# A change to a kernel

A Trainium2 kernel in raw Bass. Each change is traced through the code before it is run; then its result is given, and at the end why.

## The inputs

From the reference program:

~~~python
kernel_name = 'mk_perceiver_d1_seqx_r2_a6c956'
~~~

The reference program's inputs, by name, type and shape:

~~~text
x: float32 [8, 64, 512]
ctx_1024: float32 [8, 1601, 512]
L0_xattn_Wq: float32 [512, 512]
L0_xattn_bq: float32 [512]
L0_xattn_Wk: float32 [512, 512]
L0_xattn_bk: float32 [512]
L0_xattn_Wv: float32 [512, 512]
L0_xattn_bv: float32 [512]
L0_xattn_ln_gamma: float32 [512]
L0_xattn_ln_beta: float32 [512]
L0_attn_q_weight: float32 [512, 16, 32]
L0_attn_v_weight: float32 [512, 16, 32]
L0_attn_out_w: float32 [512, 512]
L0_attn_out_b: float32 [512]
L0_ffn_w_q: float32 [512, 512]
L0_ffn_w_k: float32 [512, 512]
L0_ffn_w_gate: float32 [512, 64]
L0_ffn_value_experts: float32 [8, 8, 512, 64]
L0_ffn_output_experts: float32 [8, 8, 64, 512]
~~~

## The kernel

This version passes the check below. Parts that the changes do not touch are left out, as marked.

~~~python
from contextlib import ExitStack
from math import sqrt
import concourse.bass as bass
from concourse import mybir
F32 = mybir.dt.float32
F32R = mybir.dt.float32r
BF16 = mybir.dt.bfloat16
ALU = mybir.AluOpType
ACT = mybir.ActivationFunctionType
AX_X = mybir.AxisListType.X
P = 128
MASKED = -1e30
LN_EPS = 1e-5
def perceiver_block(nc, a, out):
    B, S, D = a["x"].shape
    T = a["ctx_1024"].shape[1]
    N = B * S
    KC = D // P
    NT = N // P
# ... lines 20 to 22 left out
    NSLOT = CH * ROWS + 1
    H1 = 16
    D1 = D // H1
    H2 = 8
    D2 = D // H2
    NE = 8
    NG = S // 16
    INV1 = 1.0 / sqrt(D1)
    SCALE2 = float(D2) ** -0.5
    NADD = NSLOT - 1
    SUMMED = [ROWS * c + ROWS - 1 for c in range(CH)] + [NADD]
    assert (N, D, KC, NT, CH, NG) == (512, 512, 4, 4, 3, 4) and 0 < REM < P
    with ExitStack() as ctx:
        def sb(name, shape, dt=F32):
            return ctx.enter_context(nc.sbuf_tensor(name, shape, dt))
        def sem(name):
            return ctx.enter_context(nc.semaphore(name))
        raw = sb("raw", [P, NSLOT, D])
        hi = sb("hi", [P, NSLOT, D], F32R)
        lo = sb("lo", [P, NSLOT, D], F32R)
        xres = sb("xres", [P, NT, D])
        xn = sb("xn", [P, NT, D])
        qT = sb("qT", [P, KC, N])
        g32 = sb("g32", [P, KC, D])
        mb = sb("mb", [P, KC, D])
        wk = sb("wk", [P, KC, D])
        kv = sb("kv", [P, B, D])
        sx = sb("sx", [P, B, D])
        wvh = sb("wvh", [P, KC, D], F32R)
        wvl = sb("wvl", [P, KC, D], F32R)
# ... lines 53 to 59 stand in the diff
        identb = sb("identb", [P, P], BF16)
        headmask = sb("headmask", [P, P])
        samepos = sb("samepos", [P, P])
        sqb = sb("sqb", [P, NG, H1])
# ... lines 64 to 70 stand in the diff
        mv = sb("mv", [P, NT, 2])
        vareps = sb("vareps", [P, NT])
        rstd = sb("rstd", [P, NT])
        negmax = sb("negmax", [P, 2, 4])
        rz = sb("rz", [P, 2, 4])
# ... lines 76 to 86 stand in the diff
        wg_lo = lo[:, 8, :].rearrange("p (k n) -> p k n", n=P)
        sxf = sx[:, :, :].rearrange("p b d -> p (b d)")
        vv = sxf[:, 0:NG * H1 * (D1 + 1)].rearrange("p (g h e) -> p g h e", g=NG, h=H1)
# ... lines 90 to 97 left out
        gmax = sb("gmax", [P, NT * H2])
        acc = ctx.enter_context(nc.psum_tensor("acc", [P, 3, 512], F32))
        mir = ctx.enter_context(nc.psum_tensor("mir", [P, 3, 512], F32))
        bank = [acc[:, n, :] for n in range(3)] + [mir[:, n, :] for n in range(3)] + [
# ... lines 102 to 108 stand in the diff
        s_stats, s_aggr, s_var, s_rstd, s_norm = (
            [sem(f"{s}{n}") for n in range(4)] for s in ("s_stats", "s_aggr", "s_var", "s_rstd", "s_norm"))
        xT_mm, xT_hi, xT_lo = sem("xT_mm"), sem("xT_hi"), sem("xT_lo")
# ... lines 112 to 122 stand in the diff
        d_mm, d_exp, d_kept, sqb_mm, sqb_done, sv_mm, sv_rz, sv_done = (
            sem(s) for s in ("d_mm", "d_exp", "d_kept", "sqb_mm", "sqb_done", "sv_mm", "sv_rz", "sv_done"))
        lg_mm, mx_done, nm_done, e_done, eT_mm, eT_done, pv_mm, rz_done, pv_done = (
            sem(s) for s in ("lg_mm", "mx_done", "nm_done", "e_done", "eT_mm", "eT_done", "pv_mm", "rz_done", "pv_done"))
# ... lines 127 to 133 left out
        W_Q1, W_OUT, W_Q2, W_K2, W_VE, W_OE = 0, 1, 2, 3, 4, 4 + NE
        w_fixed = [a["qw"], a["owT"], a["wq2"], a["wk2"]]
        def blocks(w):
            return w.rearrange("(k p) n -> p k n", p=P)
        def half(h):
            return slice(4 * h, 4 * h + 4)
# ... lines 140 to 143 left out
        def last_block(t):
            return t[:, 15 * P:16 * P]
# ... lines 146 to 152 stand in the diff
            pe.matmul(dst, wh, xh, start=first, stop=False)
            pe.matmul(dst, wh, xl, start=False, stop=False)
            return pe.matmul(dst, wl, xh, start=False, stop=last)
        @block.sync
        def _(sp):
# ... lines 158 to 173 left out
            def next_ctx(b, c):
                sp.wait_ge(ctx_sum, b * NADD + (SUMMED[c] - NADD))
                load_ctx(b, c)
            next_ctx(1, 0)
# ... lines 178 to 209 stand in the diff
            sp.wait_ge(w_lo, 3)
            sp.dma_start(raw[:, half(0), :], blocks(a["wq2"])).then_inc(ld_w[0], 16)
            sp.wait_ge(w_lo, 4)
            sp.dma_start(raw[:, half(1), :], blocks(a["wk2"])).then_inc(ld_w[1], 16)
# ... lines 214 to 230 left out
        def _(pool):
            pool.memset(ident[:, :], 0.0).then_inc(consts, 1)
            pool.memset(identb[:, :], 0.0).then_inc(consts, 1)
            pool.memset(headmask[:, :], 1.0).then_inc(consts, 1)
# ... lines 235 to 240 stand in the diff
            for e in range(NE):
                pool.memset(tie4[:, :, e], float(NE - e)).then_inc(consts, 1)
            pool.wait_ge(consts, 8 + NE)
            for m in (ident, identb):
# ... lines 245 to 252 left out
            def rstd_of(n, i):
                pool.wait_ge(s_var[n], i + 1)
                pool.tensor_tensor(rstd[:, i:i + 1], vareps[:, i:i + 1], expo[:, 0:1], ALU.pow).then_inc(s_rstd[n], 1)
# ... lines 256 to 273 left out
            def masks():
# ... lines 275 to 289 left out
                pool.affine_select(out=cz[:, :, 0, :], in_=cz[:, :, 0, :], compare_op=ALU.is_ge, fill=MASKED, base=S - 1,
                                   pattern=[[0, 4], [0, S]], channel_multiplier=-1).then_inc(bfconst, 1)
            sums(0, True)
# ... lines 293 to 325 stand in the diff
            pool.wait_ge(sv_mm, H1 // 2)
            pool.memset(vals[:, :, :, :], 0.0).then_inc(v_zero, 1)
            pool.wait_ge(v_zero, 1)
            pool.memset(vals[:, :, :, D2:D2 + 1], 1.0).then_inc(v_zero, 1)
            def add_values(e):
                for i in range(NT):
                    pool.wait_ge(v_gated, e * NT + i + 1)
                    v = vals[:, i, :, 0:D2]
                    pool.tensor_tensor(v, v, tmp[:, i % 2, :].rearrange("p (h k) -> p h k", k=D2), ALU.add).then_inc(v_added, 1)
            with pool.Fori(0, NE) as e:
                add_values(e)
        @block.scalar
# ... lines 338 to 344 stand in the diff
                act.wait_ge(ld_ctx[c], b * 16 + 16)
                if not first:
                    act.wait_ge(gram_mm, b * 4 + c - 3)
                act.activation(hi[0:k, r, :], raw[0:k, r, :], ACT.Copy).then_inc(ctx_hi, 1)
            def cross_rows(b, first):
                act.wait_ge(gram_mm, b * 4 + 4)
                if not first:
                    act.wait_ge(mir_mm, b)
# ... lines 353 to 358 stand in the diff
                    act.wait_ge(gt_mm, b)
                act.activation(upper(g32f, 5 * P), acc[:, :, 0:3 * P], ACT.Copy).then_inc(g_up, 1)
                act.activation(last_block(g32f), acc[:, 2, 3 * P:4 * P], ACT.Copy).then_inc(g_up, 1)
            def gh_high(b, first):
                if first:
                    act.wait_ge(q_mm, KC)
                else:
                    act.wait_ge(m_mm, b * 4)
                    act.wait_ge(gl_done, b * 3)
                act.wait_ge(g_add, b * 5 + 5)
                act.wait_ge(gt_mm, b + 1)
                act.activation(lower(ghf), mir[:, 0:2, :].rearrange("p m n -> p (m n)")[:, 0:6 * P].rearrange("p (m n) -> p m n", m=3),
# ... lines 371 to 378 stand in the diff
                ctx_high(0, c, True)
            act.wait_ge(ld_wq, 16)
            act.activation(wvh[:, :, :], mb[:, :, :], ACT.Copy).then_inc(w_hi, 1)
            xT_high(0)
# ... lines 383 to 388 left out
            with act.Fori(1, B - 1) as b:
# ... lines 390 to 393 left out
                m_copy(b - 1)
                gh_high(b, False)
# ... lines 396 to 426 stand in the diff
                act.wait_ge(d_mm, h // 2 + 1)
                if h >= 8:
                    act.wait_ge(sv_mm, h // 2 - 3)
                for g in range(NG):
                    cols = slice(g * P, (g + 1) * P)
# ... lines 432 to 487 left out
        def _(pe):
            def value_query_products():
                pe.wait_ge(ld_qv, 32)
                pe.wait_ge(q_done, KC)
                for c in range(KC):
                    for k in range(KC):
                        cols = slice(c * P, (c + 1) * P)
                        mm = pe.matmul(bank[7][:, cols], kv[:, k, cols], kv[:, 4 + k, cols], start=(k == 0), stop=(k == KC - 1))
                mm.then_inc(c_mm, 1)
            def transposes(n):
                for i in range(NT):
                    pe.wait_ge(s_norm[(None, 2, 3)[n]], i + 1)
                    for k in range(KC):
                        mm = pe.transpose(bank[k][:, i * P:(i + 1) * P], xn[:, i, k * P:(k + 1) * P], ident[:, :])
                        if i == NT - 1:
                            mm.then_inc(xT_mm, 1)
# ... lines 504 to 513 left out
            def first_queries(part):
# ... lines 515 to 517 left out
                for c in (2 * part, 2 * part + 1):
                    if part:
                        pe.wait_ge(q_done, c - 1)
                    for k in range(KC):
                        cols = slice(c * P, (c + 1) * P)
                        mm = three(pe, bank[6 + c % 2][:, :], wvh[:, k, cols], wvl[:, k, cols], gh[:, k, :], gl[:, k, :],
                                   k == 0, k == KC - 1)
                    mm.then_inc(q_mm, 1)
            def project(wh, wl, banks, n):
# ... lines 527 to 533 stand in the diff
                    mm.then_inc(q_mm, 1)
            def gram(b, first):
                for c in range(CH + 1):
                    if first and c >= 2:
                        first_transposes(c - 2)
                    r, kk = chunk(c)
                    pe.wait_ge(ctx_lo, b * 4 + c + 1)
                    for t in range(r.start, r.stop):
                        start, stop = t == 0, t == NSLOT - 1
                        if start and not first:
                            pe.wait_ge(g_add, b * 5)
                        block = [slice(m * P, (m + 1) * P) for m in range(KC)]
                        hb = hi[0:kk, t, :].rearrange("p (j n) -> p j n", n=P)
                        lb = lo[0:kk, t, :].rearrange("p (j n) -> p j n", n=P)
                        w = hi[0:kk, t, block[0]]
                        pe.matmul(acc[:, 0, 0:3 * P], w, hb[:, 0:3, :], start=start, stop=False, skip_group_check=True)
                        pe.matmul(acc[:, 0, P:3 * P], w, lb[:, 1:3, :], start=False, stop=stop, skip_group_check=True)
                        pe.matmul(mir[:, 2, 0:2 * P], w, lb[:, 0:4:3, :], start=start, stop=stop, skip_group_check=True)
                        w = hi[0:kk, t, block[1]]
                        pe.matmul(acc[:, 1, 0:3 * P], w, hb[:, 1:4, :], start=start, stop=False, skip_group_check=True)
                        pe.matmul(acc[:, 1, P:3 * P], w, lb[:, 2:4, :], start=False, stop=stop, skip_group_check=True)
                        pe.matmul(mir[:, 2, 2 * P:4 * P], w, lb[:, 0:2, :], start=False, stop=stop, skip_group_check=True)
                        w = hi[0:kk, t, block[2]]
                        pe.matmul(acc[:, 2, 0:2 * P], w, hb[:, 2:4, :], start=start, stop=stop, skip_group_check=True)
                        if start and not first:
                            pe.wait_ge(gl_done, b * 3 - 2)
                        pe.matmul(mir[:, 0, :], w, lb, start=start, stop=stop, skip_group_check=True)
                        w = hi[0:kk, t, block[3]]
                        pe.matmul(acc[:, 2, 2 * P:4 * P], w, hb[:, 0:4:3, :], start=False, stop=stop, skip_group_check=True)
                        mm = pe.matmul(mir[:, 1, :], w, lb, start=start, stop=stop, skip_group_check=True)
                    mm.then_inc(gram_mm, 1)
            def mirror(b):
                pe.wait_ge(cr_act, b * 2 + 2)
                pe.wait_ge(cr_dve, b + 1)
                c2, c3 = cross[:, 0, :], cross[:, 1, :]
                blk = lambda row, n: row[:, n * P:(n + 1) * P]
                c01 = cross[:, 2, :]
                for m, row in enumerate(((blk(c01, 0), blk(c01, 2), blk(c2, 0)),
                                         (blk(c01, 3), blk(c2, 1), blk(c3, 1)),
                                         (blk(c2, 2), blk(c3, 2), blk(c01, 1), blk(c3, 3)))):
                    for n, src in enumerate(row):
                        mm = pe.transpose(mir[:, m, n * P:(n + 1) * P], src, ident[:, :])
                mm.then_inc(mir_mm, 1)
            def g_transposes(b):
                pe.wait_ge(g_add, b * 5 + 5)
# ... lines 579 to 611 stand in the diff
            first_queries(1)
            value_query_products()
# ... lines 614 to 676 stand in the diff
                heads = (2 * p, 2 * p + 1)
                c = p // 2
                if p == 0:
# ... lines 680 to 685 stand in the diff
                    j = slice(D1 * (h % 4), D1 * (h % 4) + D1)
                    pe.matmul(bank[h % 4][:, :], neghalf[j, :], wvh[j, c, :], start=True, stop=False)
                for h in heads:
                    j = slice(D1 * (h % 4), D1 * (h % 4) + D1)
                    pe.matmul(bank[h % 4][:, :], neghalf[j, :], wvl[j, c, :], start=False, stop=False)
                for g in range(NG):
                    cols = slice(g * P, (g + 1) * P)
# ... lines 693 to 734 left out
            for i in range(NT):
                for k in range(KC):
# ... lines 737 to 739 left out
                    rows = slice(i * P, (i + 1) * P)
# ... lines 741 to 759 left out
            def logits_2(u):
# ... lines 761 to 768 left out
                for n in range(4):
                    h = 2 * n + hh
                    j, c, rows = slice(D2 * (h % 2), D2 * (h % 2) + D2), h // 2, slice(i * P, (i + 1) * P)
# ... lines 772 to 778 left out
            def value_products(e, slot, first):
                pe.wait_ge(w_lo, e + 7)
                for i in range(NT):
# ... lines 782 to 785 left out
                    for k in range(KC):
                        rows = slice(i * P, (i + 1) * P)
# ... lines 788 to 810 left out
            def output_products(e, slot, bh, bl, first, last, between=lambda: None):
                pe.wait_ge(w_lo, e + (7 + NE))
                for i in range(NT):
                    if i == 2:
                        between()
                    for k in range(KC):
                        if i == 0:
                            pe.wait_ge(oT_lo, e * 4 + k + 1)
                        rows = slice(i * P, (i + 1) * P)
# ... lines 820 to 835 left out
        def _(dve):
# ... lines 837 to 843 left out
            def norm_back(n, i):
                src = xn if n == 1 else xres
                dve.wait_ge(s_rstd[n], i + 1)
                dve.tensor_scalar(xn[:, i, :], src[:, i, :], mv[:, i, 0:1], rstd[:, i:i + 1],
# ... lines 848 to 854 stand in the diff
                dve.tensor_scalar(qT[:, k, :], bank[6 + k % 2][:, :], bq[:, k:k + 1], INV1, ALU.add, ALU.mult).then_inc(q_done, 1)
            def ctx_low(b, c):
# ... lines 857 to 880 left out
            def gl_low(b):
                dve.wait_ge(gh_done, b * 3 + 1)
                dve.tensor_tensor(lower(glf), mir[:, 0:2, :].rearrange("p m n -> p (m n)")[:, 0:6 * P].rearrange("p (m n) -> p m n", m=3),
                                  lower(ghf).bitcast(F32), ALU.subtract).then_inc(gl_done, 1)
                dve.wait_ge(g_add, b * 5 + 5)
                dve.wait_ge(gh_done, b * 3 + 3)
                dve.tensor_tensor(upper(glf, 5 * P), upper(g32f, 5 * P), upper(ghf, 5 * P).bitcast(F32), ALU.subtract).then_inc(gl_done, 1)
# ... lines 888 to 894 stand in the diff
            ctx_low(0, 0)
            ctx_low(0, 1)
# ... lines 897 to 919 left out
            dve.wait_ge(consts, 12 + NE)
# ... lines 921 to 926 stand in the diff
                cross_copy(b, False)
                ctx_low(b + 1, 0)
                sum_copy(b)
                g_sums(b, False)
                gl_low(b)
# ... lines 932 to 1000 stand in the diff
                dve.wait_ge(bfconst, 2 * (P // 16) - 1)
                e = kv[:, h % 8, :].rearrange("p (g n) -> p g n", n=P)
                dve.scalar_tensor_tensor(out=e, in0=e, scalar=1.0, in1=samepos[:, :].unsqueeze(1).broadcast_to([P, NG, P]),
                                         op0=ALU.min, op1=ALU.mult).then_inc(d_kept, 1)
# ... lines 1005 to 1156 left out
    D = x.shape[-1]
# ... lines 1158 to 1179 left out
~~~

## The check

Each version is built for the chip and then run in the instruction-level simulator with its race detector on. The run must end, and the outputs must be finite and agree with the reference within bounds. A version can fail by a data race, a semaphore race, a deadlock, NaN or inf, wrong values, a read of memory that it has not written, or a refusal by the build. The simulator fills memory that was never written with NaN and refuses most reads of bytes that still belong to an earlier tile.

## Change 1, to the kernel above

~~~diff
--- before.py
+++ after.py
@@ -53,7 +53,6 @@
         gh = sb("gh", [P, KC, D], F32R)
         gl = sb("gl", [P, KC, D], F32R)
         par = sb("par", [P, 3, D])
-        bv8 = sb("bv8", [B, D])
         psum_tmp = sb("psum_tmp", [P, D])
         bq = sb("bq", [P, KC])
         ident = sb("ident", [P, P])
@@ -64,7 +63,13 @@
         causal = sb("causal", [P, 4 * P], BF16)
         neghalf = sb("neghalf", [P, P], F32R)
         cb = sb("cb", [P, KC, P])
-        scol = sb("scol", [P, KC, B])
+        scol = sb("scol", [P, KC, 4 * B])
+        scol_h = sb("scol_h", [P, KC, 4 * B], F32R)
+        scol_l = sb("scol_l", [P, KC, 4 * B], F32R)
+        halves = sb("halves", [P, 48])
+        hm4 = sb("hm4", [64, 4])
+        which = sb("which", [64, 16])
+        batch_of = sb("batch_of", [64, B])
         ones = sb("ones", [P, 1])
         expo = sb("expo", [P, NT])
         stats = sb("stats", [P, NT, 6])
@@ -76,11 +81,9 @@
         gamma, beta, out_b = par[:, 0, :], par[:, 1, :], par[:, 2, :]
         cross = par
         g32f, ghf, glf = (t[:, :, :].rearrange("p k n -> p (k n)") for t in (g32, gh, gl))
-        a2 = sx[0:2, :, :]
-        b2 = raw[0:2, 4:12, :]
+        left, right, srow = raw[0:64, 12, :], raw[0:64, 11, :], raw[:, 10, :]
         wv_raw = sx[:, 4:8, :]
-        rk = raw[0:B, 12, :]
-        rv = psum_tmp[0:B, :]
+        z = sx[:, 0:4, :]
         tmp = raw[:, 9:11, :]
         wg_raw = raw[:, 8, :].rearrange("p (k n) -> p k n", n=P)
         wg_hi = hi[:, 8, :].rearrange("p (k n) -> p k n", n=P)
@@ -102,7 +105,7 @@
             ctx.enter_context(nc.psum_tensor(f"bank{n}", [P, 512], F32)) for n in (6, 7)]
         ld_x, ld_qv, ld_wq, ld_wv, ld_wk, ld_par = (sem(s) for s in ("ld_x", "ld_qv", "ld_wq", "ld_wv", "ld_wk", "ld_par"))
         ld_ctx = [sem(f"ld_ctx{c}") for c in range(CH + 1)]
-        ld_wv2, ld_rows, ld_bvrow, ld_wg = (sem(s) for s in ("ld_wv2", "ld_rows", "ld_bvrow", "ld_wg"))
+        ld_bk, ld_bv, ld_wg = (sem(s) for s in ("ld_bk", "ld_bv", "ld_wg"))
         ld_w = [sem("ld_w0"), sem("ld_w1")]
         consts, bfconst = sem("consts"), sem("bfconst")
         c_mm, c_done, ld_bq = sem("c_mm"), sem("c_done"), sem("ld_bq")
@@ -112,11 +115,13 @@
         w_hi, w_lo = sem("w_hi"), sem("w_lo")
         q_mm, q_done = sem("q_mm"), sem("q_done")
         ctx_hi, ctx_lo, ctx_sum, sum_out = (sem(s) for s in ("ctx_hi", "ctx_lo", "ctx_sum", "sum_out"))
-        gram_mm, cr_act, cr_dve, g_up, mir_mm, g_add, gt_mm, gh_done, gl_done, ld_bv8 = (
-            sem(s) for s in ("gram_mm", "cr_act", "cr_dve", "g_up", "mir_mm", "g_add", "gt_mm", "gh_done", "gl_done", "ld_bv8"))
+        gram_mm, cr_act, cr_dve, g_up, mir_mm, g_add, gt_mm, gh_done, gl_done = (
+            sem(s) for s in ("gram_mm", "cr_act", "cr_dve", "g_up", "mir_mm", "g_add", "gt_mm", "gh_done", "gl_done"))
         m_mm, m_done, kv_mm, kv_done = (sem(s) for s in ("m_mm", "m_done", "kv_mm", "kv_done"))
-        s_mm, s_done, r_mm, rk_done, rv_done, r2_mm, r2_tmp, r2_even, r2_done = (
-            sem(s) for s in ("s_mm", "s_done", "r_mm", "rk_done", "rv_done", "r2_mm", "r2_tmp", "r2_even", "r2_done"))
+        half_ones, s_mm, srow_done, sT_mm, s_done, sl_done, r_mm, pick_done = (
+            sem(s) for s in ("half_ones", "s_mm", "srow_done", "sT_mm", "s_done", "sl_done", "r_mm", "pick_done"))
+        bk_near, rk_near, rv_sum, right_near, rb_done, r2_mm, r2_done = (
+            sem(s) for s in ("bk_near", "rk_near", "rv_sum", "right_near", "rb_done", "r2_mm", "r2_done"))
         att_mm, y_done, xb_done, z_done, x1_done, ob_done = (
             sem(s) for s in ("att_mm", "y_done", "xb_done", "z_done", "x1_done", "ob_done"))
         qq_done, qq_hi, qq_lo, vv_mm, vv_done, vv_one = (sem(s) for s in ("qq_done", "qq_hi", "qq_lo", "vv_mm", "vv_done", "vv_one"))
@@ -146,7 +151,21 @@
         def lower(t):
             return t[:, P:16 * P].rearrange("p (m n) -> p m n", m=3)[:, :, 2 * P:4 * P]
         def xT_bank(n, k):
-            return k if n else 6 + k % 2
+            return (6 + k % 2, (1, 2, 4, 5)[k], k)[n]
+        def q1_bank(c):
+            return bank[(3, 0, 6, 7)[c]]
+        def vv_bank(g):
+            return bank[(1, 2, 4, 5)[g]]
+        def att_bank(i):
+            return bank[(5, 0, 3, 7)[i]]
+        def right_of(b):
+            return raw[0:64, 4 + b, :] if b < B - 1 else psum_tmp[0:64, :]
+        def by_tile(t):
+            return t.rearrange("p (c j d) -> p c j d", j=4, d=D1)
+        def near4(rows):
+            return hm4[rows, :].unsqueeze(1).unsqueeze(3).broadcast_to([rows.stop - rows.start, KC, 4, D1])
+        def pair(n):
+            return slice(2 * P * n, 2 * P * n + 2 * P)
         def near_out(p):
             return bank[4 + p % 4][:, 0:2 * NG * (D1 + 1)]
         def three(pe, dst, wh, wl, xh, xl, first, last):
@@ -178,32 +197,21 @@
             sp.dma_start(wv_raw, blocks(a["WvT"])).then_inc(ld_wv, 16)
             next_ctx(1, 1)
             sp.dma_start(wk[:, :, :], blocks(a["WkT"])).then_inc(ld_wk, 16)
-            sp.dma_start(bv8[:, :], a["bv"].rearrange("(o d) -> o d", o=1).broadcast_to([B, D])).then_inc(ld_bv8, 16)
             next_ctx(1, 2)
             next_ctx(1, 3)
             with sp.Fori(2, B) as b:
                 for c in range(CH + 1):
                     next_ctx(b, c)
+            sp.wait_ge(ctx_lo, 4 * B)
+            sp.wait_ge(ctx_sum, NADD * B)
+            sp.dma_start(left[0:32, :], a["bk"].rearrange("(o d) -> o d", o=1).broadcast_to([32, D])).then_inc(ld_bk, 16)
+            sp.dma_start(right, a["bv"].rearrange("(o d) -> o d", o=1).broadcast_to([64, D])).then_inc(ld_bv, 16)
+            sp.dma_start(raw[:, half(0), :], blocks(a["qw"])).then_inc(ld_w[0], 16)
             sp.wait_ge(mir_mm, B)
             sp.wait_ge(g_add, 5 * B)
             for t, name in ((gamma, "gamma"), (beta, "beta"), (out_b, "out_b")):
                 sp.dma_start(t, a[name].rearrange("(o d) -> o d", o=1).broadcast_to([P, D])).then_inc(ld_par, 16)
-            sp.wait_ge(gh_done, 3 * B)
-            sp.wait_ge(gl_done, 3 * B)
-            sp.wait_ge(gt_mm, B)
-            sp.dma_start(g32[:, :, :], blocks(a["WvT"])).then_inc(ld_wv2, 16)
-            sp.wait_ge(ctx_lo, 4 * B)
-            sp.wait_ge(ctx_sum, NADD * B)
-            row = lambda name: a[name].rearrange("(o d) -> o d", o=1).unsqueeze(1).broadcast_to([1, B, D])
-            sp.dma_start(b2[0:1, :, :], row("bv")).then_inc(ld_bvrow, 16)
-            sp.dma_start(raw[:, half(0), :], blocks(a["qw"])).then_inc(ld_w[0], 16)
-            sp.wait_ge(s_mm, 1)
-            sp.dma_start(a2[1:2, :, :], row("bk")).then_inc(ld_rows, 16)
-            sp.wait_ge(rk_done, 1)
-            sp.dma_start(a2[0:1, :, :], rk).then_inc(ld_rows, 16)
-            sp.wait_ge(rv_done, 1)
-            sp.dma_start(b2[1:2, :, :], rv).then_inc(ld_rows, 16)
-            sp.wait_ge(r2_mm, B)
+            sp.wait_ge(kv_mm, B)
             sp.dma_start(raw[:, half(1), :], blocks(a["owT"])).then_inc(ld_w[1], 16)
             sp.wait_ge(wg_hi_done, 1)
             sp.dma_start(wg_raw[:, :, 0:H2 * NE], blocks(a["wg"])).then_inc(ld_wg, 16)
@@ -235,6 +243,9 @@
             pool.memset(samepos[:, :], 0.0).then_inc(consts, 1)
             pool.memset(causal[:, :], 0.0).then_inc(consts, 1)
             pool.memset(ones[:, :], 1.0).then_inc(consts, 1)
+            pool.memset(halves[:, :], 0.0).then_inc(half_ones, 1)
+            pool.wait_ge(half_ones, 1)
+            pool.memset(halves[:, 16:32], 1.0).then_inc(half_ones, 1)
             pool.memset(expo[:, :], -0.5).then_inc(consts, 1)
             pool.memset(neghalf[:, :].bitcast(F32), -0.5).then_inc(consts, 1)
             tie4 = tie[:, :].rearrange("p (g e) -> p g e", e=NE)
@@ -293,33 +304,24 @@
             masks()
             with pool.Fori(1, B) as b:
                 sums(b, False)
-            def mask_heads(b):
-                pool.wait_ge(r2_tmp, b + 1)
-                kvb = kv[:, b, :].rearrange("p (k n) -> p k n", n=P)
-                pool.tensor_tensor(kvb, kvb, headmask[:, :].unsqueeze(1).broadcast_to([P, KC, P]), ALU.mult).then_inc(r2_even, 1)
             pool.wait_ge(s_norm[0], NT)
             pool.wait_ge(ld_par, 48)
             for i in range(NT):
                 pool.tensor_tensor(xres[:, i, :], xres[:, i, :], beta[:, :], ALU.add).then_inc(xb_done, 1)
-            mask_heads(0)
-            mask_heads(2)
             rstd_of(1, 0)
-            mask_heads(4)
+            rstd_of(1, 1)
             rstd_of(2, 0)
-            rstd_of(1, 1)
-            mask_heads(6)
             rstd_of(1, 2)
             rstd_of(2, 1)
+            rstd_of(2, 2)
             rstd_of(1, 3)
-            rstd_of(2, 2)
             rstd_of(2, 3)
             for i in range(NT):
                 pool.wait_ge(s_norm[2], i + 1)
                 pool.tensor_tensor(xres[:, i, :], xres[:, i, :], out_b[:, :], ALU.add).then_inc(ob_done, 1)
-            pool.wait_ge(r2_mm, B)
+            pool.wait_ge(kv_mm, B)
             pool.memset(vv[:, :, :, D1:D1 + 1], 1.0).then_inc(vv_one, 1)
-            pool.wait_ge(r2_mm, B)
-            pool.wait_ge(ld_rows, 48)
+            pool.wait_ge(kv_mm, B)
             pool.memset(wg_raw[:, :, H2 * NE:P], 0.0).then_inc(wg_hi_done, 1)
             for i in range(NT):
                 rstd_of(3, i)
@@ -338,7 +340,7 @@
         def _(act):
             def xT_high(n):
                 for k in range(KC):
-                    act.wait_ge(xT_mm, KC * n + k + 1)
+                    act.wait_ge(xT_mm, KC * (n + n // 2) + k + 1)
                     act.activation(gh[:, k, :], bank[xT_bank(n, k)][:, :], ACT.Copy).then_inc(xT_hi, 1)
             def ctx_high(b, c, first):
                 r, k = chunk(c)
@@ -353,6 +355,9 @@
                     act.wait_ge(g_add, b * 5)
                 for m in range(2):
                     act.activation(cross[:, m, :], bank[3 + m][:, :], ACT.Copy).then_inc(cr_act, 1)
+                if isinstance(b, int) and b == B - 1:
+                    act.wait_ge(s_mm, 1)
+                    act.activation(srow, bank[7][:, :], ACT.Copy).then_inc(srow_done, 1)
                 if not first:
                     act.wait_ge(gh_done, b * 3)
                     act.wait_ge(gl_done, b * 3)
@@ -371,8 +376,8 @@
                                ACT.Copy).then_inc(gh_done, 1)
                 act.activation(upper(ghf, 5 * P), upper(g32f, 5 * P), ACT.Copy).then_inc(gh_done, 1)
                 act.activation(last_block(ghf), last_block(g32f), ACT.Copy).then_inc(gh_done, 1)
-            def m_copy(b):
-                for m in range(KC):
+            def m_copy(b, ms=range(KC)):
+                for m in ms:
                     act.wait_ge(m_mm, b * 4 + m + 1)
                     act.activation(mb[:, m, :], bank[6 + m % 2][:, :], ACT.Copy).then_inc(m_done, 1)
             for c in range(4):
@@ -396,31 +401,46 @@
             for c in range(1, 4):
                 ctx_high(B - 1, c, False)
             cross_rows(B - 1, False)
-            m_copy(B - 2)
+            m_copy(B - 2, (0,))
+            act.wait_ge(sT_mm, 1)
+            act.activation(scol[:, :, :].rearrange("p k (b r) -> p k b r", r=4),
+                           bank[7][:, :].rearrange("p (k b r) -> p k b r", k=KC, b=B)[:, :, :, 0:4], ACT.Copy).then_inc(s_done, 1)
+            act.wait_ge(s_done, 1)
+            act.activation(scol_h[:, :, :], scol[:, :, :], ACT.Copy).then_inc(s_done, 1)
+            m_copy(B - 2, (1, 2))
+            def right_part(b):
+                act.wait_ge(right_near, 1)
+                act.activation(right_of(b), right, ACT.Copy, scale=batch_of[:, b:b + 1]).then_inc(rb_done, 1)
+            for b in range(4):
+                right_part(b)
+            m_copy(B - 2, (3,))
             gh_high(B - 1, False)
-            act.wait_ge(s_mm, 1)
-            act.activation(scol[:, :, :], bank[0][:, 0:KC * B].rearrange("p (k b) -> p k b", b=B), ACT.Copy).then_inc(s_done, 1)
-            m_copy(B - 1)
-            act.wait_ge(r_mm, 1)
-            act.activation(rk, bank[1][0:B, :], ACT.Copy).then_inc(rk_done, 1)
+            for b in range(4, B):
+                right_part(b)
             def w_high(n, slot, count):
                 act.wait_ge(ld_w[slot], 16 * count)
                 act.activation(hi[:, half(slot), :], raw[:, half(slot), :], ACT.Copy).then_inc(w_hi, 1)
             w_high(W_Q1, 0, 1)
+            m_copy(B - 1)
+            def xT_pair_high(n, h):
+                for k in range(KC):
+                    act.wait_ge(xT_mm, KC + KC * h + k + 1)
+                    act.activation(gh[:, k, pair(h)], bank[xT_bank(n, k)][:, pair(h)], ACT.Copy).then_inc(xT_hi, 1)
+            xT_pair_high(1, 0)
+            xT_pair_high(1, 1)
             w_high(W_OUT, 1, 1)
-            xT_high(1)
             def regroup(t):
                 return t.rearrange("p (g t q) -> p t g q", t=P // 16, q=16)
             for k in range(KC):
                 act.wait_ge(q_mm, KC + k + 1)
-                act.activation(regroup(qT[:, k, :]), bank[4 + k][:, :].rearrange("p (t g q) -> p t g q", g=NG, q=16),
+                act.activation(regroup(qT[:, k, :]), q1_bank(k)[:, :].rearrange("p (t g q) -> p t g q", g=NG, q=16),
                                ACT.Copy).then_inc(q_done, 1)
-                act.activation(regroup(xn[:, k, :]), bank[4 + k][:, :].rearrange("p (t g q) -> p t g q", g=NG, q=16),
+                act.activation(regroup(xn[:, k, :]), q1_bank(k)[:, :].rearrange("p (t g q) -> p t g q", g=NG, q=16),
                                ACT.Square).then_inc(qq_done, 1)
                 act.wait_ge(qq_done, k + 1)
                 act.activation(wvh[:, k, :], xn[:, k, :], ACT.Copy).then_inc(qq_hi, 1)
             act.wait_ge(sqb_mm, 1)
-            act.activation(sqb[:, :, :], bank[4][:, 0:NG * H1].rearrange("p (g h) -> p g h", h=H1), ACT.Copy,
+            act.activation(sqb[:, :, :], bank[3][:, 0:NG * H1].rearrange("p (g h) -> p g h", h=H1), ACT.Copy,
                            scale=-INV1).then_inc(sqb_done, 1)
             act.wait_ge(sqb_done, 1)
             def nearness(h):
@@ -527,7 +547,7 @@
                 for c in range(KC):
                     for k in range(KC):
                         if c == 0:
-                            pe.wait_ge(xT_lo, KC * n + k + 1)
+                            pe.wait_ge(xT_lo, KC * (n + n // 2) + k + 1)
                         cols = slice(c * P, (c + 1) * P)
                         mm = three(pe, bank[banks + c][:, :], wh[:, k, cols], wl[:, k, cols],
                                    gh[:, k, :], gl[:, k, :], k == 0, k == KC - 1)
@@ -579,33 +599,44 @@
                 for n, (row, col) in enumerate(((3, 0), (0, 1), (0, 2), (1, 2), (1, 3), (2, 3))):
                     mm = pe.transpose(mir[:, n // 4, (n % 4) * P:(n % 4 + 1) * P], g32[:, row, col * P:(col + 1) * P], ident[:, :])
                 mm.then_inc(gt_mm, 1)
-            def kv_of(b, first, halfway, between):
-                pe.wait_ge(gl_done, b * 3 + 3)
-                if first:
+            def m_part(b, m, first):
+                if first and m == 0:
                     pe.wait_ge(w_lo, 2)
                     pe.wait_ge(q_done, KC)
                     pe.wait_ge(ld_wk, 16)
-                for m in range(KC):
-                    if m == 2:
-                        halfway()
-                    if first and m == 1:
-                        pe.wait_ge(c_done, 1)
-                    if not first and m == 0:
-                        pe.wait_ge(kv_done, b)
-                    if not (first and m < 2):
-                        pe.wait_ge(m_done, b * 4 + m - 1)
+                if m == 0:
+                    pe.wait_ge(gl_done, b * 3 + 3)
+                if first and m == 1:
+                    pe.wait_ge(c_done, 1)
+                if not first and m == 0:
+                    pe.wait_ge(kv_done, b)
+                if not (first and m < 2):
+                    pe.wait_ge(m_done, b * 4 + m - 1)
+                for k in range(KC):
+                    rows = slice(m * P, (m + 1) * P)
+                    mm = three(pe, bank[6 + m % 2][:, :], gh[:, k, rows], gl[:, k, rows], wvh[:, k, :], wvl[:, k, :],
+                               k == 0, k == KC - 1)
+                mm.then_inc(m_mm, 1)
+            def kv_part(b):
+                pe.wait_ge(m_done, b * 4 + 4)
+                last = isinstance(b, int) and b == B - 1
+                if last:
+                    pe.wait_ge(rb_done, B)
+                for c in range(KC):
+                    cols = slice(c * P, (c + 1) * P)
                     for k in range(KC):
-                        rows = slice(m * P, (m + 1) * P)
-                        mm = three(pe, bank[6 + m % 2][:, :], gh[:, k, rows], gl[:, k, rows], wvh[:, k, :], wvl[:, k, :],
-                                   k == 0, k == KC - 1)
-                    mm.then_inc(m_mm, 1)
+                        mm = pe.matmul(bank[6][:, cols], wk[:, k, cols], mb[:, k, cols], start=(k == 0), stop=(k == KC - 1 and not last))
+                    if last:
+                        mm = pe.matmul(bank[6][:, cols], left[:, cols], right_of(b)[:, cols], start=False, stop=True)
+                mm.then_inc(kv_mm, 1)
+            def kv_of(b, first, halfway, between):
+                m_part(b, 0, first)
+                m_part(b, 1, first)
+                halfway()
+                m_part(b, 2, first)
+                m_part(b, 3, first)
                 between()
-                pe.wait_ge(m_done, b * 4 + 4)
-                for c in range(KC):
-                    for k in range(KC):
-                        cols = slice(c * P, (c + 1) * P)
-                        mm = pe.matmul(bank[6][:, cols], wk[:, k, cols], mb[:, k, cols], start=(k == 0), stop=(k == KC - 1))
-                mm.then_inc(kv_mm, 1)
+                kv_part(b)
             gram(0, True)
             first_queries(0)
             mirror(0)
@@ -614,63 +645,121 @@
             g_transposes(0)
             gram(1, False)
             kv_of(0, True, lambda: mirror(1), lambda: g_transposes(1))
-            with pe.Fori(2, B) as b:
+            with pe.Fori(2, B - 1) as b:
                 gram(b, False)
                 kv_of(b - 1, False, lambda: mirror(b), lambda: g_transposes(b))
-            pe.wait_ge(sum_out, B)
-            for b in range(B):
+            gram(B - 1, False)
+            def row_sums():
+                pe.wait_ge(half_ones, 2)
+                pe.wait_ge(sum_out, B)
+                pe.wait_ge(m_done, 4 * (B - 2))
+                for odd in range(2):
+                    for j in range(4):
+                        mm = pe.matmul(bank[7][32 * j:32 * j + 32, :], halves[:, 16 - 16 * odd:48 - 16 * odd], sx[:, 2 * j + odd, :],
+                                       start=(odd == 0), stop=(odd == 1))
+                mm.then_inc(s_mm, 1)
+            def turn_sums():
+                pe.wait_ge(srow_done, 1)
                 for k in range(KC):
-                    mm = pe.matmul(bank[0][:, k * B + b:k * B + b + 1], sx[:, b, k * P:(k + 1) * P], ones[:, :], start=True, stop=True)
-            mm.then_inc(s_mm, 1)
-            pe.wait_ge(s_done, 1)
-            def sum_rows(n, w):
+                    mm = pe.transpose(bank[7][:, k * P:(k + 1) * P], srow[:, k * P:(k + 1) * P], ident[:, :])
+                mm.then_inc(sT_mm, 1)
+            def sum_rows():
+                pe.wait_ge(g_up, 2 * B)
+                pe.wait_ge(sl_done, 1)
                 for k in range(KC):
-                    mm = pe.matmul(bank[n][0:B, :], scol[:, k, :], w[:, k, :], start=(k == 0), stop=(k == KC - 1))
+                    pe.matmul(bank[0][32:64, :], scol[:, k, :], wk[:, k, :], start=(k == 0), stop=(k == KC - 1))
+                    mm = three(pe, bank[0][0:32, :], scol_h[:, k, :], scol_l[:, k, :], wvh[:, k, :], wvl[:, k, :],
+                               k == 0, k == KC - 1)
                 mm.then_inc(r_mm, 1)
-            def v_rows():
-                pe.wait_ge(ld_wv2, 16)
-                sum_rows(2, g32)
-            sum_rows(1, wk)
-            kv_of(B - 1, False, lambda: None, v_rows)
             def rank2(b):
                 if b == 0:
-                    pe.wait_ge(ld_rows, 48)
-                    pe.wait_ge(ld_bvrow, 16)
+                    pe.wait_ge(bk_near, 1)
+                    pe.wait_ge(rk_near, 1)
+                pe.wait_ge(rb_done, b + 1)
                 if b >= 2:
-                    pe.wait_ge(r2_tmp, b - 1)
+                    pe.wait_ge(r2_done, b - 1)
                 for c in range(KC):
                     cols = slice(c * P, (c + 1) * P)
-                    mm = pe.matmul(bank[3 + b % 2][:, cols], a2[:, b, cols], b2[:, b, cols], start=True, stop=True)
+                    mm = pe.matmul(bank[1 + b % 2][:, cols], left[:, cols], right_of(b)[:, cols], start=True, stop=True)
                 mm.then_inc(r2_mm, 1)
             def attend(i):
+                if i == 0:
+                    pe.wait_ge(mir_mm, B)
+                    pe.wait_ge(g_add, 5 * B)
                 if i == 1:
+                    pe.wait_ge(rk_near, 1)
+                    pe.wait_ge(right_near, 1)
+                if i == 2:
+                    pe.wait_ge(gl_done, 3 * B - 2)
+                pe.wait_ge(r2_done, min(2 * i + 2, B - 1))
+                if i == NT - 1:
                     pe.wait_ge(kv_done, B)
-                pe.wait_ge(r2_even, i + 1)
-                pe.wait_ge(r2_done, i + 1)
-                for b in (2 * i, 2 * i + 1):
-                    for c in range(KC):
+                for c in range(KC):
+                    for b in (2 * i, 2 * i + 1):
                         cols = slice(c * P, (c + 1) * P)
                         p0 = S * (b % 2)
-                        mm = pe.matmul(bank[(5, 6, 7, 4)[i]][p0:p0 + S, cols], qT[:, c, b * S:(b + 1) * S], kv[:, b, cols],
+                        mm = pe.matmul(att_bank(i)[p0:p0 + S, cols], qT[:, c, b * S:(b + 1) * S], kv[:, b, cols],
                                        start=True, stop=True)
                 mm.then_inc(att_mm, 1)
-            for b in range(B):
-                rank2(b)
-                if b >= 3 and b % 2:
-                    attend((b - 3) // 2)
+            row_sums()
+            m_part(B - 2, 0, False)
+            turn_sums()
+            mirror(B - 1)
+            pe.wait_ge(s_done, 1)
+            m_part(B - 2, 1, False)
+            sum_rows()
+            m_part(B - 2, 2, False)
+            m_part(B - 2, 3, False)
+            g_transposes(B - 1)
+            kv_part(B - 2)
+            rank2(0)
+            rank2(1)
+            rank2(2)
+            attend(0)
+            rank2(3)
+            rank2(4)
+            attend(1)
+            rank2(5)
+            rank2(6)
+            attend(2)
+            kv_of(B - 1, False, lambda: None, lambda: None)
             attend(NT - 1)
-            transposes(1)
+            def transposes_1(i):
+                pe.wait_ge(s_norm[2], i + 1)
+                for k in range(KC):
+                    mm = pe.transpose(bank[xT_bank(1, k)][:, i * P:(i + 1) * P], xn[:, i, k * P:(k + 1) * P], ident[:, :])
+                    if i % 2:
+                        mm.then_inc(xT_mm, 1)
+            def project_1(n):
+                for c in range(KC):
+                    if n == 0:
+                        pe.wait_ge(y_done, (3, 2, 0, 4)[c])
+                    for k in range(KC):
+                        if c == 0:
+                            pe.wait_ge(xT_lo, KC + KC * n + k + 1)
+                        cols = slice(c * P, (c + 1) * P)
+                        mm = three(pe, q1_bank(c)[:, pair(n)], hi[:, k, cols], lo[:, k, cols], gh[:, k, pair(n)], gl[:, k, pair(n)],
+                                   k == 0, k == KC - 1)
+                    if n:
+                        mm.then_inc(q_mm, 1)
+            pe.wait_ge(r2_done, B - 1)
+            pe.wait_ge(gl_done, 3 * B)
+            transposes_1(0)
+            transposes_1(1)
             pe.wait_ge(w_lo, 3)
-            project(hi[:, half(0), :], lo[:, half(0), :], 4, 1)
+            project_1(0)
+            transposes_1(2)
+            transposes_1(3)
+            project_1(1)
             for g in range(NG):
                 for c in range(KC):
                     pe.wait_ge(q_done, KC + c + 1)
-                    mm = pe.matmul(bank[g][:, c * P:(c + 1) * P], qT[:, c, g * P:(g + 1) * P], cb[:, c, :], start=True, stop=True)
+                    mm = pe.matmul(vv_bank(g)[:, c * P:(c + 1) * P], qT[:, c, g * P:(g + 1) * P], cb[:, c, :], start=True, stop=True)
                 mm.then_inc(vv_mm, 1)
             for c in range(KC):
                 pe.wait_ge(qq_done, c + 1)
                 for g in range(NG):
-                    mm = pe.matmul(bank[4][:, g * H1 + 4 * c:g * H1 + 4 * c + 4], xn[:, c, g * P:(g + 1) * P],
+                    mm = pe.matmul(bank[3][:, g * H1 + 4 * c:g * H1 + 4 * c + 4], xn[:, c, g * P:(g + 1) * P],
                                    headmask[:, :].rearrange("p (h d) -> p h d", d=D1)[:, :, 0], start=True, stop=True)
             mm.then_inc(sqb_mm, 1)
             def distances(p):
@@ -680,6 +769,8 @@
                     pe.wait_ge(vv_done, NG)
                 if p % 2 == 0:
                     pe.wait_ge(qq_lo, c + 1)
+                if p == 1:
+                    pe.wait_ge(sqb_done, 1)
                 if p >= 2:
                     pe.wait_ge(d_exp, 8 * (p - 1))
                 for h in heads:
@@ -848,7 +939,7 @@
                                   ALU.subtract, ALU.mult).then_inc(s_norm[n], 1)
             def xT_low(n):
                 for k in range(KC):
-                    dve.wait_ge(xT_hi, KC * n + k + 1)
+                    dve.wait_ge(xT_hi, KC * (n + n // 2) + k + 1)
                     dve.tensor_tensor(gl[:, k, :], bank[xT_bank(n, k)][:, :], gh[:, k, :].bitcast(F32), ALU.subtract).then_inc(xT_lo, 1)
             def query_copy(k):
                 dve.wait_ge(q_mm, k + 1)
@@ -888,7 +979,8 @@
                 dve.tensor_tensor(last_block(glf), last_block(g32f), last_block(ghf).bitcast(F32), ALU.subtract).then_inc(gl_done, 1)
             def kv_copy(b):
                 dve.wait_ge(kv_mm, b + 1)
-                dve.tensor_copy(kv[:, b, :], bank[6][:, :]).then_inc(kv_done, 1)
+                dve.tensor_tensor(kv[:, b, :].rearrange("p (k n) -> p k n", n=P), bank[6][:, :].rearrange("p (k n) -> p k n", n=P),
+                                  headmask[:, :].unsqueeze(1).broadcast_to([P, KC, P]), ALU.mult).then_inc(kv_done, 1)
             def sum_copy(b):
                 dve.wait_ge(ctx_sum, b * NADD + NADD)
                 dve.tensor_scalar(sx[:, b, :], psum_tmp[:, :], 1.0, None, ALU.mult).then_inc(sum_out, 1)
@@ -921,6 +1013,11 @@
             dve.scalar_tensor_tensor(out=cb[:, :, :], in0=bank[7][:, :].rearrange("p (k n) -> p k n", n=P), scalar=INV1,
                                      in1=headmask[:, :].unsqueeze(1).broadcast_to([P, KC, P]),
                                      op0=ALU.mult, op1=ALU.mult).then_inc(c_done, 1)
+            sub = ident[0:64, 0:64]
+            dve.tensor_reduce(hm4[:, :], sub.rearrange("p (n j) -> p j n", j=4), AX_X, ALU.add).then_inc(pick_done, 1)
+            dve.tensor_reduce(which[:, :], sub.rearrange("p (n j) -> p n j", j=4), AX_X, ALU.add).then_inc(pick_done, 1)
+            dve.wait_ge(pick_done, 2)
+            dve.tensor_tensor(batch_of[:, :], which[:, 0:B], which[:, B:2 * B], ALU.add).then_inc(pick_done, 1)
             with dve.Fori(1, B - 1) as b:
                 for c in range(1, 4):
                     ctx_low(b, c)
@@ -932,69 +1029,84 @@
                 kv_copy(b - 1)
             for c in range(1, 4):
                 ctx_low(B - 1, c)
+            sum_copy(B - 1)
             cross_copy(B - 1, False)
-            sum_copy(B - 1)
             g_sums(B - 1, False)
+            dve.wait_ge(s_done, 2)
+            dve.tensor_tensor(scol_l[:, :, :], scol[:, :, :], scol_h[:, :, :].bitcast(F32), ALU.subtract).then_inc(sl_done, 1)
+            dve.wait_ge(ld_bk, 16)
+            top, low = slice(0, 32), slice(32, 64)
+            dve.tensor_tensor(by_tile(left[top, :]), by_tile(left[top, :]), near4(top), ALU.mult).then_inc(bk_near, 1)
+            dve.wait_ge(r_mm, 1)
+            dve.wait_ge(ld_bv, 16)
+            dve.scalar_tensor_tensor(out=right[top, :], in0=right[top, :], scalar=float(T), in1=bank[0][top, :],
+                                     op0=ALU.mult, op1=ALU.add).then_inc(rv_sum, 1)
+            dve.tensor_tensor(by_tile(left[low, :]), by_tile(bank[0][low, :]), near4(low), ALU.mult).then_inc(rk_near, 1)
+            dve.wait_ge(rv_sum, 1)
+            dve.wait_ge(pick_done, 3)
+            dve.tensor_tensor(by_tile(right), by_tile(right), near4(slice(0, 64)), ALU.mult).then_inc(right_near, 1)
             gl_low(B - 1)
             kv_copy(B - 2)
-            dve.wait_ge(ld_bv8, 16)
-            dve.wait_ge(r_mm, 2)
-            dve.scalar_tensor_tensor(out=rv, in0=bv8[:, :], scalar=float(T), in1=bank[2][0:B, :],
-                                     op0=ALU.mult, op1=ALU.add).then_inc(rv_done, 1)
             def w_low(n, slot):
                 dve.wait_ge(w_hi, n + 3)
                 dve.tensor_tensor(lo[:, half(slot), :], raw[:, half(slot), :], hi[:, half(slot), :].bitcast(F32),
                                   ALU.subtract).then_inc(w_lo, 1)
-            w_low(W_Q1, 0)
-            kv_copy(B - 1)
             def rank2_add(b):
                 dve.wait_ge(r2_mm, b + 1)
                 dve.wait_ge(kv_done, b + 1)
-                dve.tensor_tensor(kv[:, b, :], kv[:, b, :], bank[3 + b % 2][:, :], ALU.add).then_inc(r2_tmp, 1)
-                if b % 2:
-                    dve.wait_ge(r2_tmp, b + 1)
-                    kvb = kv[:, b, :].rearrange("p (k n) -> p k n", n=P)
-                    dve.tensor_tensor(kvb, kvb, headmask[:, :].unsqueeze(1).broadcast_to([P, KC, P]), ALU.mult).then_inc(r2_done, 1)
+                dve.tensor_tensor(kv[:, b, :], kv[:, b, :], bank[1 + b % 2][:, :], ALU.add).then_inc(r2_done, 1)
             def part1_out(i):
                 dve.wait_ge(s_norm[0], i + 1)
                 dve.wait_ge(att_mm, i + 1)
-                dve.tensor_tensor(xn[:, i, :], xn[:, i, :], bank[(5, 6, 7, 4)[i]][:, :], ALU.add).then_inc(y_done, 1)
+                dve.tensor_tensor(xn[:, i, :], xn[:, i, :], att_bank(i)[:, :], ALU.add).then_inc(y_done, 1)
                 dve.wait_ge(y_done, i + 1)
                 norm_front(1, i)
+                dve.wait_ge(s_aggr[1], i + 1)
+                if i == 0:
+                    dve.wait_ge(ld_par, 48)
+                dve.scalar_tensor_tensor(out=z[:, i, :], in0=xn[:, i, :], scalar=mv[:, i, 0:1], in1=gamma[:, :],
+                                         op0=ALU.subtract, op1=ALU.mult).then_inc(z_done, 1)
             def part1_residual(i):
-                norm_back(1, i)
-                dve.wait_ge(s_norm[1], i + 1)
-                dve.tensor_tensor(mb[:, i, :], xn[:, i, :], gamma[:, :], ALU.mult).then_inc(z_done, 1)
+                dve.wait_ge(s_rstd[1], i + 1)
                 dve.wait_ge(z_done, i + 1)
                 dve.wait_ge(xb_done, i + 1)
-                dve.tensor_tensor(xres[:, i, :], xres[:, i, :], mb[:, i, :], ALU.add).then_inc(x1_done, 1)
+                dve.scalar_tensor_tensor(out=xres[:, i, :], in0=z[:, i, :], scalar=rstd[:, i:i + 1], in1=xres[:, i, :],
+                                         op0=ALU.mult, op1=ALU.add).then_inc(x1_done, 1)
                 dve.wait_ge(x1_done, i + 1)
                 norm_front(2, i)
+            def xT_pair_low(n, h, ks):
+                for k in ks:
+                    dve.wait_ge(xT_hi, KC + KC * h + k + 1)
+                    dve.tensor_tensor(gl[:, k, pair(h)], bank[xT_bank(n, k)][:, pair(h)], gh[:, k, pair(h)].bitcast(F32),
+                                      ALU.subtract).then_inc(xT_lo, 1)
             for b in range(4):
                 rank2_add(b)
             part1_out(0)
-            for b in range(4, 6):
-                rank2_add(b)
+            rank2_add(4)
+            rank2_add(5)
+            part1_out(1)
+            rank2_add(6)
             part1_residual(0)
-            part1_out(1)
-            for b in range(6, B):
-                rank2_add(b)
+            part1_out(2)
+            w_low(W_Q1, 0)
+            part1_residual(1)
             norm_back(2, 0)
-            part1_out(2)
-            part1_residual(1)
+            part1_residual(2)
+            norm_back(2, 1)
+            kv_copy(B - 1)
+            norm_back(2, 2)
             part1_out(3)
-            norm_back(2, 1)
-            part1_residual(2)
+            xT_pair_low(1, 0, (0, 1))
             part1_residual(3)
-            norm_back(2, 2)
+            xT_pair_low(1, 0, (2, 3))
             norm_back(2, 3)
-            xT_low(1)
+            xT_pair_low(1, 1, range(KC))
             for k in range(KC):
                 dve.wait_ge(qq_hi, k + 1)
                 dve.tensor_tensor(wvl[:, k, :], xn[:, k, :], wvh[:, k, :].bitcast(F32), ALU.subtract).then_inc(qq_lo, 1)
             for g in range(NG):
                 dve.wait_ge(vv_mm, g + 1)
-                dve.tensor_copy(vv[:, g, :, 0:D1], bank[g][:, :].rearrange("p (h e) -> p h e", e=D1)).then_inc(vv_done, 1)
+                dve.tensor_copy(vv[:, g, :, 0:D1], vv_bank(g)[:, :].rearrange("p (h e) -> p h e", e=D1)).then_inc(vv_done, 1)
             w_low(W_OUT, 1)
             def keep_near(h):
                 dve.wait_ge(d_exp, 4 * (h + 1))
~~~

### Trace

1. Hunks in order.
   - Buffers: `bv8` goes. `scol` widens to `[P, KC, 4 * B]`, and `scol_h`, `scol_l`, `halves`, `hm4` `[64, 4]`, `which` `[64, 16]` and `batch_of` `[64, B]` appear.
   - Views: `a2`, `b2`, `rk`, `rv` give way to `left`, `right`, `srow` (raw slots 12, 11, 10) and `z` in `sx[:, 0:4]`.
   - Semaphores: the row ones are replaced by `half_ones`, `srow_done`, `sT_mm`, `sl_done`, `pick_done`, `bk_near`, `rk_near`, `rv_sum`, `right_near`, `rb_done`.
   - Helpers: `q1_bank`, `vv_bank`, `att_bank`, `right_of`, `by_tile`, `near4`, `pair`.
   - SP: bk, bv and qw load after the context; owT waits on `kv_mm`.
   - Pool: `halves` is set and `mask_heads` is removed.
   - ACT: `srow`, `scol` and `right_part` copies, and paired transposes.
   - PE: `row_sums`, `turn_sums`, `sum_rows`, a new `rank2`, and the last `kv_part` with an extra matmul.
   - DVE: masked `kv_copy`, two `tensor_reduce` and an add for the selectors, then `rank2_add`, `part1_out`, `part1_residual`.

2. Space. `bv8` returned 512 * 4 = 2048 bytes per partition. `scol` grows from 128 to 512 bytes, `scol_h` and `scol_l` take 512 each, `halves` 192, `hm4` 16, `which` 64, `batch_of` 32. Growth is 384 + 1024 + 304 = 1712 bytes, below what was returned. Closed, small padding aside.

3. `row_sums`. For odd = 0 the stationary is `halves[:, 16:48]`, ones in its first 16 columns; for odd = 1 it is `halves[:, 0:32]`, ones in its last 16. Output rows 32j to 32j+15 get batch 2j, and rows 32j+16 to 32j+31 batch 2j+1, so row 16b + r holds batch b. Does a second group's start disturb the first? Each j is its own 32-partition quadrant, and the Trainium skill's PSUM page makes the zero region bank × written quadrants. The four groups in bank 7 are independent. `half_ones >= 2` covers both memsets, and `m_done >= 4 * (B - 2)` covers the earlier readers of bank 7.

4. `srow` is raw slot 10, a former context slot. Do its readers finish before ACT overwrites it? ACT waits `s_mm >= 1`. PE issues `row_sums` after `gram(B - 1)`, whose waits reach `ctx_lo` = 4B, and waits `sum_out >= B`, which `sum_copy` raises only after `ctx_sum` reaches B * NADD. DVE's and Pool's readings of raw are therefore finished.

5. `scol`. `turn_sums` puts column k*128 + 16b + r into bank 7. The view `(k b r)` has 4 * 8 * 16 = 512 elements, and `[:, :, :, 0:4]` gives 32 columns per k, column 4b + r. `sum_rows` then has 32 rows, row 4b + r for batch b: the `three` chain writes bank 0 rows 0 to 31, and the plain chain writes rows 32 to 63. The quadrants differ, so the interleaved starts are independent. `g_up >= 2 * B` and `sl_done >= 1` precede them; DVE raises the latter after `g_sums(B - 1)`.

6. Selectors on DVE. `sub = ident[0:64, 0:64]`, read after `dve.wait_ge(consts, 12 + NE)` earlier in the same block. For `hm4`, `sub.rearrange("p (n j) -> p j n", j=4)` has shape [64, 4, 16]; reducing X removes n = 16 and gives [64, 4]. `hm4[p, j]` is 1 where p % 4 == j. The output `hm4[:, :]` is [64, 4], so the shapes agree.

7. The next line is `dve.tensor_reduce(which[:, :], sub.rearrange("p (n j) -> p j n", j=4), AX_X, ALU.add)`. Is its output shape the same as its result? The input is again [64, 4, 16], and reducing the innermost axis yields 4 values per partition. `which` was declared `[64, 16]`, so the destination names 16 elements per partition.

8. Could 16 be meant by a different reading of the pattern? With `j=4` over 64 columns, n is 16 and the printed order is "p j n". A result of 16 would need j innermost, one sum per group of four columns. The consumer confirms the intent: `batch_of = which[:, 0:B] + which[:, B:2 * B]` takes columns 0 to 7 and 8 to 15, marking rows 4b..4b+3 and 32+4b..32+4b+3 for batch b. Those 16 columns cannot come from a reduction whose result has 4.

9. What meets the mismatch? The operands disagree in free size before any data moves, and the shapes are Python constants while the kernel is traced. A builder that checks a reduction's output shape refuses the line. The skill's page on write accounting says that a dst pattern promising more elements than the program writes hangs the NEFF; that would be the outcome if nothing checked. If only four columns were written, `which[:, 4:16]` would stay unwritten and be read by the add. Every branch fails, and the line runs unconditionally once.

10. Remaining places, briefly. `right_of(b)` uses raw slots 4 to 10 and `psum_tmp` for b = 7. Slot 10 is overwritten by `right_part(6)` after `right_near`, which follows `r_mm`, itself after the transposes of `srow`. `psum_tmp` is last read by `sum_copy(B - 1)`, ahead of `right_near` through `s_mm`. owT into slots 4 to 7 waits `kv_mm >= B`, after every `rank2` on PE's in-order stream.

11. Order around the new waits. PE's `m_part(B - 2, 1)` waits `s_done`, which ACT raises after `m_copy(B - 2, (0,))`. ACT's `right_part(0)` waits `right_near`, which DVE raises after `r_mm`, and PE reaches `sum_rows` without needing it. `m_part(B - 2, 3)` needs `m_done` for m = 1, copied before `right_part`. No cycle appears. `attend(NT - 1)` waits `r2_done >= min(8, 7)` = 7 and `kv_done >= 8`; `rank2_add` runs seven times, and batch 7 is added inside `kv_part`. The counts agree.

12. Weighing. The waits and banks traced hold. The [64, 4] result against the [64, 16] output of `which` is certain on every schedule and is met while the instruction is created, before the simulator starts. A refusal by the build is the forecast; a read of unwritten columns or wrong selectors is the fallback if the shape were left unchecked.

Verdict before the run: the build refuses it (chance of passing: 4 in 100).

### Result

The version passed the check. It also gave the right result on a Trainium2 chip.

## Why change 1 passed

A near version failed with a data race:

~~~text
PsumBankConflict: PSUM bank conflict (core 0): PE WRITE(acc) and the earlier Activation READ(acc) both use PSUM bank 0, partitions 0-31, and nothing orders them: the earlier instruction is Activation instruction #152 and engine PE is only synchronized with Activation instructions through #148.
Prior Instruction I-694 : ACT Activation out=[dt.float32@xn_set+512:[[2048, 128], [16, 8], [128, 4], [1, 16]]] in=[dt.float32@acc_set:[[1536, 128], [1, 512]], 0, 1, 0] func=ActivationFunctionType.Square  update:S[qq_done]++1
[cut]
~~~

From that version to this one:

~~~diff
--- before.py
+++ after.py
@@ -155,4 +155,6 @@
         def q1_bank(c):
             return bank[(3, 0, 6, 7)[c]]
+        def vv_bank(g):
+            return bank[(1, 2, 4, 5)[g]]
         def att_bank(i):
             return bank[(5, 0, 3, 7)[i]]
@@ -439,5 +441,5 @@
                 act.activation(wvh[:, k, :], xn[:, k, :], ACT.Copy).then_inc(qq_hi, 1)
             act.wait_ge(sqb_mm, 1)
-            act.activation(sqb[:, :, :], bank[4][:, 0:NG * H1].rearrange("p (g h) -> p g h", h=H1), ACT.Copy,
+            act.activation(sqb[:, :, :], bank[3][:, 0:NG * H1].rearrange("p (g h) -> p g h", h=H1), ACT.Copy,
                            scale=-INV1).then_inc(sqb_done, 1)
             act.wait_ge(sqb_done, 1)
@@ -753,10 +755,10 @@
                 for c in range(KC):
                     pe.wait_ge(q_done, KC + c + 1)
-                    mm = pe.matmul(bank[g][:, c * P:(c + 1) * P], qT[:, c, g * P:(g + 1) * P], cb[:, c, :], start=True, stop=True)
+                    mm = pe.matmul(vv_bank(g)[:, c * P:(c + 1) * P], qT[:, c, g * P:(g + 1) * P], cb[:, c, :], start=True, stop=True)
                 mm.then_inc(vv_mm, 1)
             for c in range(KC):
                 pe.wait_ge(qq_done, c + 1)
                 for g in range(NG):
-                    mm = pe.matmul(bank[4][:, g * H1 + 4 * c:g * H1 + 4 * c + 4], xn[:, c, g * P:(g + 1) * P],
+                    mm = pe.matmul(bank[3][:, g * H1 + 4 * c:g * H1 + 4 * c + 4], xn[:, c, g * P:(g + 1) * P],
                                    headmask[:, :].rearrange("p (h d) -> p h d", d=D1)[:, :, 0], start=True, stop=True)
             mm.then_inc(sqb_mm, 1)
@@ -768,4 +770,6 @@
                 if p % 2 == 0:
                     pe.wait_ge(qq_lo, c + 1)
+                if p == 1:
+                    pe.wait_ge(sqb_done, 1)
                 if p >= 2:
                     pe.wait_ge(d_exp, 8 * (p - 1))
@@ -1103,5 +1107,5 @@
             for g in range(NG):
                 dve.wait_ge(vv_mm, g + 1)
-                dve.tensor_copy(vv[:, g, :, 0:D1], bank[g][:, :].rearrange("p (h e) -> p h e", e=D1)).then_inc(vv_done, 1)
+                dve.tensor_copy(vv[:, g, :, 0:D1], vv_bank(g)[:, :].rearrange("p (h e) -> p h e", e=D1)).then_inc(vv_done, 1)
             w_low(W_OUT, 1)
             def keep_near(h):
~~~

The near version broke at PSUM reuse right after the second projection. Its results lie in banks 3, 0, 6, 7 (`q1_bank`), and ACT reads each twice: a Copy that raises `q_done`, then a Square that raises `qq_done`.

The near version put the value products in `bank[g]`. For g = 0, c = 0, PE waits only for `q_done` 5, the Copy of k = 0, then writes bank 0, which holds the projection of k = 1. The message names that pair: PE WRITE(acc) in bank 0 against the Square into `xn_set+512`, which is k = 1. #148 is likely the Copy of k = 0, four activations before #152.

`return bank[(1, 2, 4, 5)[g]]` avoids this. Those banks held the transposes, and `project_1(1)` waits `xT_lo` up to 4 + 4 + 4 = 12, after ACT's and DVE's last reads.

Since bank 4 is now taken, the `sqb` product moves to bank 3; its first write waits `qq_done` 1, after both reads of k = 0. `distances(1)` reuses bank 3 for head 3, and `pe.wait_ge(sqb_done, 1)` covers ACT's copy.

The deciding rule is in the message and on the Trainium skill's PSUM page: engines sharing a bank and quadrant must be ordered.

The trace in hindsight. Steps 7 to 9 went wrong, and with them the refusal that step 12 calls certain and the verdict. They took `which[:, :]` to receive four sums for sixteen columns, and forecast a certain failure on every schedule. The pass, and the right result on the chip, rule that out: the reduction must fill all sixteen columns. That takes the order `p n j`, a [64, 16, 4] input reduced to 16 sums; step 7 gave the `which` line the `p j n` of the `hm4` line. Step 8 itself derived the needed order, sums over groups of four, from `batch_of`; that should have prompted a second look at the operand before a verdict. Step 9 also listed a refusal, a hang and unwritten columns without any message supporting one.

No step visited `vv_bank(g)[:, c * P:(c + 1) * P]`, the `sqb` product in `bank[3]`, or `if p == 1:`. Step 12's claim that the banks traced hold left these out. Listing the Copy and Square of each `q1_bank(k)` beside the `q_done` wait would have shown why bank 0 is unusable there. The recounts in steps 2, 3, 5 and 11 stand.

To carry over. When a change moves matmul outputs between PSUM banks, list every reader of each reused bank and check that the wait before the new write covers the last one, not only the copy that feeds the matmul.
